# A change to a kernel

A Trainium2 kernel in raw Bass. Each change is traced through the code before it is run; then its result is given, and at the end why.

## The inputs

From the reference program:

~~~python
kernel_name = 'mk_prb_d1_jaxref_r8_a4a056'
~~~

The reference program's inputs, by name, type and shape:

~~~text
L0_attn_residual: float32 [32, 256, 128]
L0_attn_W_Q: float32 [16, 128, 64]
L0_attn_W_K: float32 [16, 128, 64]
L0_attn_W_V: float32 [16, 128, 64]
L0_attn_W_O: float32 [1024, 128]
L0_attn_b_Q: float32 [16, 64]
L0_attn_b_K: float32 [16, 64]
L0_attn_b_V: float32 [16, 64]
L0_attn_b_O: float32 [128]
L0_ffn_Wq: float32 [128, 128]
L0_ffn_routers: float32 [255, 128]
L0_ffn_leaf_keys: float32 [256, 128]
L0_ffn_leaf_values: float32 [256, 128]
L0_ffn_Wout_w: float32 [128, 128]
L0_ffn_Wout_b: float32 [128]
~~~

## The kernel

This version passes the check below. Parts that the changes do not touch are left out, as marked.

~~~python
import concourse.bass as bass
from concourse import mybir
from contextlib import ExitStack
def attention_and_tree_ffn(nc, x, wq_t, wk_t, wv, wo, bq_t, bk_t, bv, bo, ffn_wq, routers_t,
                           leaf_values_t, wout_t, wout_b, out):
    f32 = mybir.dt.float32
    f32r = mybir.dt.float32r
    ALU = mybir.AluOpType
    ACT = mybir.ActivationFunctionType
    BATCH, SEQ, DM = x.shape
    DH, HEADS, _ = wq_t.shape
    P = 128
    QT = SEQ // P
    PAIRS = HEADS // 2
    E = HEADS * DH
    NODES = routers_t.shape[1]
    LEAVES = NODES + 1
    DEPTH = LEAVES.bit_length() - 1
    LC = LEAVES // P
    SCALE = float(DH) ** -0.5
    EPS = 1e-5
    BLOCKS = 3 * P
    MASKED = -3.0e38
    VH = 512
    VQ = QT * E // VH
    PBUF = 4
    SLOTS = BATCH * PAIRS
    LOOP = 2 * PAIRS
    FIRST, START = -PAIRS, PAIRS
    TURNS = (SLOTS - START) // LOOP
    END = START + TURNS * LOOP
    T_LAG, V_LAG, O_LAG = 2, 4, 5
    SUM_SLOT = O_LAG - 1
    LAST = SLOTS + SUM_SLOT + 1
    TWOS = PAIRS // 2
    x_v = x.rearrange("b (t p) m -> b p t m", p=P)
    out_v = out.rearrange("b (t p) m -> b p t m", p=P)
    with ExitStack() as ctx:
        def sb(name, shape, dt=f32):
            return ctx.enter_context(nc.sbuf_tensor(name, shape, dt))
        def bank(name):
            return ctx.enter_context(nc.psum_tensor(name, [P, 512], f32))
        def sem(name):
            return ctx.enter_context(nc.semaphore(name))
        wqt = sb("wqt", [DH, HEADS, DM])
        wkt = sb("wkt", [DH, HEADS, DM])
        wv_f = sb("wv_f", [DM, E])
        wo_f = sb("wo_f", [P, PAIRS, DM])
        bqt = sb("bqt", [DH, HEADS])
        bkt = sb("bkt", [DH, HEADS])
        bv_b = sb("bv_b", [P, E])
        bo_b = sb("bo_b", [P, DM])
        wb_b = sb("wb_b", [P, DM])
        fwq = sb("fwq", [DM, DM])
        rt = sb("rt", [DM, LEAVES])
        lvt = sb("lvt", [DM, LEAVES])
        wot = sb("wot", [DM, DM])
        a_f = sb("a_f", [DM, HEADS, DM])
        a_hi = sb("a_hi", [DM, HEADS, DM], f32r)
        a_lo = sb("a_lo", [DM, HEADS, DM], f32r)
        wv_hi = sb("wv_hi", [DM, E], f32r)
        wv_lo = sb("wv_lo", [DM, E], f32r)
        rw_f = sb("rw_f", [DM, LEAVES])
        rw_hi = sb("rw_hi", [DM, LEAVES], f32r)
        rw_lo = sb("rw_lo", [DM, LEAVES], f32r)
        wo_hi = sb("wo_hi", [P, PAIRS, DM], f32r)
        wo_lo = sb("wo_lo", [P, PAIRS, DM], f32r)
        lw = sb("lw", [P, LC, DM])
        qbias = sb("qbias", [DM, HEADS])
        kbias_f = sb("kbias_f", [DM, HEADS])
        bqbk = sb("bqbk", [DH, HEADS])
        bqbk_sum = sb("bqbk_sum", [P, QT, HEADS])
        out_bias = sb("out_bias", [P, DM])
        ident = sb("ident", [P, P])
        ones = sb("ones", [P, P])
        mask = sb("mask", [P, BLOCKS])
# ... lines 77 to 82 left out
        eps = sb("eps", [P, QT])
# ... lines 84 to 86 left out
        xt_hi = [sb(f"xt_hi{i}", [DM, SEQ], f32r) for i in range(2)]
        xt_lo = [sb(f"xt_lo{i}", [DM, SEQ], f32r) for i in range(2)]
# ... lines 89 to 91 left out
        v_sb = [sb(f"v_sb{i}", [P, QT, E]) for i in range(2)]
# ... lines 93 to 110 left out
        ps_t = bank("ps_t")
        ps_o = bank("ps_o")
        ps_w = bank("ps_w")
        ps_x = bank("ps_x")
        loaded_qk = sem("loaded_qk")
        loaded_rest = sem("loaded_rest")
        const_set = sem("const_set")
        ident_made = sem("ident_made")
        mask_made = sem("mask_made")
        a_made = sem("a_made")
        a_kept = sem("a_kept")
        small_made = sem("small_made")
        rw_made = sem("rw_made")
        lw_made = sem("lw_made")
        lw_kept = sem("lw_kept")
        bqbk_made = sem("bqbk_made")
        setup_copied = sem("setup_copied")
        wo_made = sem("wo_made")
        setup_act = sem("setup_act")
        setup_dve = sem("setup_dve")
        waits_over = sem("waits_over")
        x_in = [sem("x_in0"), sem("x_in1")]
        stored = [sem("stored0"), sem("stored1")]
# ... lines 134 to 143 left out
        row_kept = sem("row_kept")
        row_scaled = sem("row_scaled")
        v_done = sem("v_done")
        v_kept = sem("v_kept")
        logits_done = sem("logits_done")
        tanh_made = sem("tanh_made")
# ... lines 150 to 176 left out
        def wait(eng, s, n, turn, per_turn):
            if n > 0:
                eng.wait_ge(s, count(n, turn, per_turn))
        def run(eng, slot):
            for g in range(FIRST, START):
                slot(g, None)
            with eng.Fori(0, TURNS) as turn:
                for g in range(START, START + LOOP):
                    slot(g, turn)
            for g in range(END, LAST + 1):
                slot(g, None)
        def is_pair(g):
            return 0 <= g < SLOTS
        def is_row(b):
            return 0 <= b < BATCH
        block = ctx.enter_context(nc.Block())
        @block.sync
        def _(sp):
            def load(dst, src, s):
                sp.dma_start(dst, src).then_inc(s, 16)
            def load_x(b, turn):
                wait(sp, res_made, b - 1, turn, 2)
                row = b if turn is None else turn * 2 + b
                sp.dma_start(xin[b % 2][:], x_v[bass.ds(row, 1)].rearrange("b p t m -> (b p) t m"))\
                    .then_inc(x_in[b % 2], 16)
            def store(b, turn):
                wait(sp, out_made, b + 1, turn, 2)
                row = b if turn is None else turn * 2 + b
                sp.dma_start(out_v[bass.ds(row, 1)].rearrange("b p t m -> (b p) t m"), res[b % 2][:])\
                    .then_inc(stored[b % 2], 16)
            load_x(0, None)
            load(wqt[:], wq_t, loaded_qk)
            load(wkt[:], wk_t, loaded_qk)
            load(bqt[:], bq_t, loaded_qk)
            load(bkt[:], bk_t, loaded_qk)
            load(wv_f[:].rearrange("m (h d) -> m h d", h=HEADS), wv.rearrange("h m d -> m h d"), loaded_rest)
            load(fwq[:], ffn_wq, loaded_rest)
            load(rt[:, 0:NODES], routers_t, loaded_rest)
            load(bv_b[:], bv.rearrange("h d -> (h d)")[None, :].to_broadcast([P, E]), loaded_rest)
            load_x(1, None)
            load(lvt[:], leaf_values_t, loaded_rest)
            load(wot[:], wout_t, loaded_rest)
            load(wo_f[:], wo.rearrange("(c p) m -> p c m", p=P), loaded_rest)
            load(bo_b[:], bo[None, :].to_broadcast([P, DM]), loaded_rest)
            load(wb_b[:], wout_b[None, :].to_broadcast([P, DM]), loaded_rest)
            load_x(2, None)
            turns = (BATCH - 4) // 2
            with sp.Fori(0, turns) as turn:
                for b in range(2):
                    load_x(b + 3, turn)
                    store(b, turn)
            for b in range(2 * turns, BATCH):
                if b + 3 < BATCH:
                    load_x(b + 3, None)
                store(b, None)
            for i in range(2):
                sp.wait_ge(stored[i], 16 * BATCH // 2)
        LOADS_QK, LOADS_REST = 4 * 16, 9 * 16
        a_banks = [ps_s[0], ps_s[1], ps_p[0], ps_p[1]]
        AH = 512 // DM
        @block.tensor
        def _(pe):
            def split_product(dst, lhs_hi, lhs_lo, rhs_hi, rhs_lo):
                nc.tensor.matmul(dst, lhs_hi, rhs_hi, start=True, stop=False)
                nc.tensor.matmul(dst, lhs_hi, rhs_lo, start=False, stop=False)
                return nc.tensor.matmul(dst, lhs_lo, rhs_hi, start=False, stop=True)
            pe.wait_ge(loaded_qk, LOADS_QK)
            for n, b in enumerate(a_banks):
                for h in range(AH * n, AH * n + AH):
                    last = nc.tensor.matmul(b[:, (h % AH) * DM:(h % AH + 1) * DM], wqt[:, h, :], wkt[:, h, :],
                                            start=True, stop=True)
                last.then_inc(a_made, 1)
            for h in range(HEADS):
                nc.tensor.matmul(ps_o[:, h:h + 1], wkt[:, h, :], bqt[:, h:h + 1], start=True, stop=True)
                nc.tensor.matmul(ps_o[:, HEADS + h:HEADS + h + 1], wqt[:, h, :], bkt[:, h:h + 1],
                                 start=True, stop=True)
            pe.wait_ge(const_set, 2)
            pe.wait_ge(bqbk_made, 1)
            nc.tensor.matmul(ps_o[:, 2 * HEADS:3 * HEADS], ones[0:DH, :], bqbk[:], start=True, stop=True)\
                .then_inc(small_made, 1)
            pe.wait_ge(loaded_rest, LOADS_REST)
            nc.tensor.matmul(ps_x[:, 0:LEAVES], fwq[:], rt[:], start=True, stop=True).then_inc(rw_made, 1)
            for c in range(LC):
                last = nc.tensor.matmul(ps_t[:, c * DM:(c + 1) * DM], lvt[:, c * P:(c + 1) * P], wot[:],
                                        start=True, stop=True)
            last.then_inc(lw_made, 1)
            pe.wait_ge(ident_made, 1)
            def transpose_probabilities(g, turn):
                wait(pe, p_scaled, g + 1, turn, LOOP)
                for h in range(2):
# ... lines 267 to 271 left out
            def scores(g, turn):
                wait(pe, t_split, g + 1, turn, LOOP)
                i, b = g % 2, g // PAIRS % 2
                if g == 0:
                    pe.wait_ge(a_kept, 4)
                for h in range(2):
                    wait(pe, exp_done[h], g, turn, LOOP)
                    nc.tensor.matmul(ps_s[h][:, 0:P], t_sb[i][:, h, 0:P], xt_f[b][:, 0:P], start=True, stop=True)
                    split_product(ps_s[h][:, P:BLOCKS], t_hi[i][:, h, :], t_lo[i][:, h, :],
                                  xt_hi[b][:], xt_lo[b][:]).then_inc(s_done[h], 1)
            def project(g, turn):
                b, n = g // PAIRS, g % PAIRS
                if n == 0:
                    wait(pe, xt_split, b + 1, turn, 2)
                if g == 0:
                    pe.wait_ge(lw_kept, 1)
                wait(pe, t_kept, g, turn, LOOP)
                for h in range(2):
                    last = split_product(ps_t[:, h * SEQ:(h + 1) * SEQ],
# ... lines 291 to 293 left out
            def attend(g, turn):
                b, n = g // PAIRS, g % PAIRS
                if n == 0:
                    wait(pe, v_kept, VQ * (b + 1), turn, 2 * VQ)
                if g == 0:
                    pe.wait_ge(setup_copied, 5)
                for h in range(2):
                    wait(pe, pt_kept[h], g + 2, turn, LOOP)
                wait(pe, at_split, g // 2, turn, LOOP // 2)
# ... lines 303 to 312 left out
            def project_out(g, turn):
                b, n, i = g // PAIRS, g % PAIRS, g // 2 % 2
                wait(pe, at_rounded, g // 2 + 1, turn, LOOP // 2)
                if g == 0:
                    pe.wait_ge(wo_made, 1)
                if n == 0:
                    wait(pe, out_made, b, turn, 2)
                for k, (w, at) in enumerate(((wo_hi, at_hi), (wo_lo, at_hi), (wo_hi, at_lo))):
# ... lines 321 to 327 left out
            def transpose_out(b, turn):
                wait(pe, sum_kept, b + 1, turn, 2)
                for t in range(QT):
                    last = nc.tensor.transpose(ps_w[:, t * DM:(t + 1) * DM], sum_t[:, t * P:(t + 1) * P], ident[:])
                last.then_inc(out_done, 1)
            def gate_logits(b, turn):
                wait(pe, v_kept, VQ * (b + 1), turn, 2 * VQ)
                for t in range(QT):
                    q = slice(t * P, (t + 1) * P)
                    last = split_product(ps_x[:, t * LEAVES:(t + 1) * LEAVES], xt_hi[b % 2][:, q],
                                         xt_lo[b % 2][:, q], rw_hi[:], rw_lo[:])
                last.then_inc(logits_done, 1)
            def transpose_leaves(b, turn):
                wait(pe, leaf_made, b + 1, turn, 2)
                wait(pe, tanh_made, min(b + 2, BATCH), turn, 2)
                for c in range(LC):
                    for t in range(QT):
# ... lines 345 to 347 left out
            def leaves_out(b, turn):
                wait(pe, leaft_kept, b + 1, turn, 2)
                for c in range(LC):
                    last = nc.tensor.matmul(ps_w[:, 0:SEQ], lw[:, c, :], leaf_t[:, c, :], start=False, stop=False,
                                            skip_group_check=True)
                last.then_inc(leaves_done, 1)
            def transpose_x(b, turn):
                wait(pe, xn_made, b + 1, turn, 2)
                wait(pe, leaft_kept, b - 1, turn, 2)
                if b == 0:
                    pe.wait_ge(setup_act, 1)
                for t in range(QT):
                    last = nc.tensor.transpose(ps_x[:, t * P:(t + 1) * P], xn[:, t, :], ident[:])
                last.then_inc(xt_done, 1)
            def row_bias(b, turn):
                wait(pe, xt_split, b + 1, turn, 2)
                if b == 0:
                    pe.wait_ge(setup_dve, 1)
                for t in range(QT):
                    last = nc.tensor.matmul(ps_x[:, t * HEADS:(t + 1) * HEADS], xt_f[b % 2][:, t * P:(t + 1) * P],
                                            kbias_f[:], start=True, stop=True)
                last.then_inc(row_done, 1)
            def values(b, j, turn):
                wait(pe, row_kept, b + 1, turn, 2)
                wait(pe, v_kept, VQ * b + j, turn, 2 * VQ)
                t, c = j // (E // VH), j % (E // VH)
                q = slice(t * P, (t + 1) * P)
                split_product(ps_x[:], xt_hi[b % 2][:, q], xt_lo[b % 2][:, q], wv_hi[:, c * VH:(c + 1) * VH],
                              wv_lo[:, c * VH:(c + 1) * VH]).then_inc(v_done, 1)
            def slot(g, turn):
                b, n = g // PAIRS, g % PAIRS
# ... lines 379 to 389 left out
                    transpose_x(b + 1, turn)
                if n == 3 and is_row(b + 1):
                    row_bias(b + 1, turn)
                if n >= 4 and is_row(b + 1):
                    values(b + 1, n - 4, turn)
                if (g - V_LAG) % 2 == 0 and is_pair(g - V_LAG):
                    attend(g - V_LAG, turn)
                if (g - O_LAG) % 2 == 0 and is_pair(g - O_LAG):
                    project_out(g - O_LAG, turn)
                if n == 2 and is_row(b - 1):
                    leaves_out(b - 1, turn)
                if n == SUM_SLOT and is_row(b - 1):
                    transpose_out(b - 1, turn)
            run(pe, slot)
        @block.vector
        def _(dve):
            V = nc.vector
            V.memset(rt[:, NODES:LEAVES], 0.0)
            V.memset(ones[:], 1.0).then_inc(const_set, 1)
            dve.wait_ge(loaded_qk, LOADS_QK)
            V.tensor_tensor(bqbk[:], bqt[:], bkt[:], ALU.mult).then_inc(bqbk_made, 1)
            for n, b in enumerate(a_banks):
                h = slice(AH * n, AH * n + AH)
                dve.wait_ge(a_made, n + 1)
                V.tensor_copy(a_f[:, h, :].rearrange("p h m -> p (h m)"), b[:]).then_inc(a_kept, 1)
                dve.wait_ge(a_kept, n + 1)
                V.tensor_copy(a_hi[:, h, :], a_f[:, h, :]).then_inc(setup_copied, 1)
                dve.wait_ge(setup_copied, n + 1)
                V.tensor_tensor(a_lo[:, h, :], a_f[:, h, :], a_hi[:, h, :].bitcast(f32), ALU.subtract)
            dve.wait_ge(small_made, 1)
            V.tensor_copy(qbias[:], ps_o[:, 0:HEADS])
            for t in range(QT):
                V.tensor_copy(bqbk_sum[:, t, :], ps_o[:, 2 * HEADS:3 * HEADS])
            V.tensor_copy(kbias_f[:], ps_o[:, HEADS:2 * HEADS]).then_inc(setup_copied, 1)
            dve.wait_ge(loaded_rest, LOADS_REST)
            V.tensor_tensor(out_bias[:], bo_b[:], wb_b[:], ALU.add)
            V.tensor_copy(wv_hi[:], wv_f[:]).then_inc(setup_copied, 1)
            dve.wait_ge(setup_copied, 6)
            V.tensor_tensor(wv_lo[:], wv_f[:], wv_hi[:].bitcast(f32), ALU.subtract)
            dve.wait_ge(setup_act, 1)
            V.tensor_copy(rw_hi[:], rw_f[:]).then_inc(setup_copied, 1)
            dve.wait_ge(setup_copied, 7)
            V.tensor_tensor(rw_lo[:], rw_f[:], rw_hi[:].bitcast(f32), ALU.subtract).then_inc(setup_dve, 1)
            V.tensor_copy(wo_hi[:], wo_f[:]).then_inc(setup_copied, 1)
            dve.wait_ge(setup_copied, 8)
            V.tensor_tensor(wo_lo[:], wo_f[:], wo_hi[:].bitcast(f32), ALU.subtract).then_inc(wo_made, 1)
            dve.wait_ge(mask_made, 1)
            def keep_transposed(g, turn):
                wait(dve, pt_done[0], g + 1, turn, LOOP)
                wait(dve, pv_done, g // 2 - 1, turn, LOOP // 2)
                V.tensor_copy(pt_sb[g % PBUF][:, 0, :], ps_p[0][:, 0:BLOCKS]).then_inc(pt_kept[0], 1)
# ... lines 441 to 500 left out
            def keep_xt(b, turn):
                i = b % 2
                wait(dve, xt_done, b + 1, turn, 2)
                wait(dve, s_done[1], PAIRS * (b - 1), turn, LOOP)
                V.tensor_copy(xt_f[i][:], ps_x[:, 0:SEQ]).then_inc(xt_kept, 1)
                wait(dve, xt_kept, 2 * b + 1, turn, 4)
                V.tensor_copy(xt_hi[i][:], xt_f[i][:]).then_inc(xt_kept, 1)
                wait(dve, xt_kept, 2 * b + 2, turn, 4)
                V.tensor_tensor(xt_lo[i][:], xt_f[i][:], xt_hi[i][:].bitcast(f32), ALU.subtract)\
                    .then_inc(xt_split, 1)
            def keep_row_bias(b, turn):
                i = b % 2
                wait(dve, row_done, b + 1, turn, 2)
                if b >= 2:
                    wait(dve, shift_made, 2 * PAIRS * (b - 1), turn, 2 * LOOP)
                V.tensor_tensor(row_b[:], ps_x[:, 0:QT * HEADS].rearrange("p (t h) -> p t h", t=QT),
                                bqbk_sum[:], ALU.add).then_inc(row_kept, 1)
                wait(dve, row_kept, b + 1, turn, 2)
                V.tensor_scalar(row_bs[:], row_b[:], SCALE, None, ALU.mult).then_inc(row_scaled, 1)
                wait(dve, row_scaled, 2 * b + 1, turn, 4)
                V.scalar_tensor_tensor(row_d[i][:], row_b[:], -SCALE, row_bs[:], ALU.mult, ALU.add)\
                    .then_inc(row_scaled, 1)
            def keep_values(b, j, turn):
                t, c = j // (E // VH), j % (E // VH)
                wait(dve, v_done, VQ * b + j + 1, turn, 2 * VQ)
                wait(dve, pv_done, TWOS * (b - 1), turn, 2 * TWOS)
                V.tensor_tensor(v_sb[b % 2][:, t, c * VH:(c + 1) * VH], ps_x[:], bv_b[:, c * VH:(c + 1) * VH],
                                ALU.add).then_inc(v_kept, 1)
            def split_attended(g, turn):
                i = g // 2 % 2
                wait(dve, at_rounded, g // 2 + 1, turn, LOOP // 2)
                wait(dve, wo_done, g // 2 - 1, turn, LOOP // 2)
                V.tensor_tensor(at_lo[i][:].rearrange("p j q -> p (j q)"), ps_o[:],
                                at_hi[i][:].bitcast(f32).rearrange("p j q -> p (j q)"), ALU.subtract)\
                    .then_inc(at_split, 1)
# ... lines 536 to 540 left out
            def slot(g, turn):
# ... lines 542 to 561 left out
                    keep_xt(b + 1, turn)
                if n == 3 and is_row(b + 1):
                    keep_row_bias(b + 1, turn)
                if n >= 4 and is_row(b + 1):
                    keep_values(b + 1, n - 4, turn)
            run(dve, slot)
        @block.scalar
        def _(act):
            A = nc.scalar
            act.wait_ge(rw_made, 1)
            A.activation(rw_f[:], ps_x[:, 0:LEAVES], ACT.Copy).then_inc(setup_act, 1)
            act.wait_ge(lw_made, 1)
            A.activation(lw[:].rearrange("p c m -> p (c m)"), ps_t[:, 0:LC * DM], ACT.Copy,
                         scale=float(0.5 ** DEPTH)).then_inc(lw_kept, 1)
            act.wait_ge(setup_copied, 5)
            def keep_transposed(g, h, turn):
                wait(act, pt_done[h], g + 1, turn, LOOP)
                wait(act, pv_done, g // 2 - 1, turn, LOOP // 2)
                A.activation(pt_sb[g % PBUF][:, h, :], ps_p[h][:, 0:BLOCKS], ACT.Copy).then_inc(pt_kept[h], 1)
            def exponentials(g, turn):
                i = g % 2
                wait(act, pt_done[1], g - PBUF + 1, turn, LOOP)
                wait(act, inv_made, g - 1, turn, LOOP)
                for h in range(2):
                    act.wait_ge(shift_made, count(2 * g + h + 1, turn, 2 * LOOP))
# ... lines 587 to 608 left out
            def gates(b, turn):
                wait(act, logits_done, b + 1, turn, 2)
                wait(act, branch_made, b, turn, 2)
                A.activation(th[:].rearrange("p t n -> p (t n)"), ps_x[:], ACT.Tanh, scale=0.5)\
                    .then_inc(tanh_made, 1)
            def keep_leaves(b, turn):
                wait(act, leaft_done, b + 1, turn, 2)
                wait(act, leaves_done, b, turn, 2)
                A.activation(leaf_t[:].rearrange("p c q -> p (c q)"), ps_x[:], ACT.Copy).then_inc(leaft_kept, 1)
# ... lines 618 to 630 left out
                    gates(b, turn)
                if n == 1 and is_row(b - 1):
                    keep_leaves(b - 1, turn)
            run(act, slot)
        @block.gpsimd
        def _(pool):
            G = nc.gpsimd
            G.memset(ident[:], 0.0)
            G.memset(minus_half[:], -0.5)
            G.memset(eps[:], EPS)
            G.memset(mask[:], 0.0).then_inc(const_set, 1)
            pool.wait_ge(const_set, 2)
            G.affine_select(out=ident[:], in_=ident[:], compare_op=ALU.not_equal, fill=1.0, base=0,
                            pattern=[[-1, P]], channel_multiplier=1).then_inc(ident_made, 1)
            G.affine_select(out=mask[:, 0:P], in_=mask[:, 0:P], compare_op=ALU.is_ge, fill=MASKED, base=0,
                            pattern=[[-1, P]], channel_multiplier=1)
            G.affine_select(out=mask[:, 2 * P:3 * P], in_=mask[:, 2 * P:3 * P], compare_op=ALU.is_ge,
                            fill=MASKED, base=0, pattern=[[-1, P]], channel_multiplier=1).then_inc(mask_made, 1)
            pool.wait_ge(setup_dve, 1)
            def scale_probabilities(g, turn):
                wait(pool, inv_made, g + 1, turn, LOOP)
                p, r = p_sb[g % PBUF], inv[g % 2]
                for t, (lo, hi) in enumerate(((0, P), (P, BLOCKS))):
                    last = G.tensor_tensor(p[:, :, lo:hi], p[:, :, lo:hi],
                                           r[:, :, t:t + 1].to_broadcast([P, 2, hi - lo]), ALU.mult)
                last.then_inc(p_scaled, 1)
            def reciprocal_deviation(b, turn):
                wait(pool, stats_made, b + 1, turn, 2)
                wait(pool, xn_made, b, turn, 2)
                G.tensor_tensor(var_eps[:], mv[:, :, 1], eps[:], ALU.add).then_inc(var_made, 1)
                wait(pool, var_made, b + 1, turn, 2)
                G.tensor_tensor(rstd[:], var_eps[:], minus_half[:], ALU.pow).then_inc(rstd_made, 1)
# ... lines 663 to 667 left out
            def tree_levels(b, levels, turn):
                for level in levels:
                    n = 2 ** level
                    if level == 1:
                        wait(pool, branch_made, b + 1, turn, 2)
                        parent = branch[:, :, 0, :]
                        wait(pool, leaft_done, b, turn, 2)
                    else:
                        parent = prob[level % 2][:, :, 0:n]
                        pool.wait_ge(level_made, count((DEPTH - 2) * b + level - 1, turn, 2 * (DEPTH - 2)))
                    last = G.tensor_tensor(
                        prob[(level + 1) % 2][:, :, 0:2 * n].rearrange("p t (n c) -> p t n c", c=2),
                        parent[:, :, :, None].to_broadcast([P, QT, n, 2]),
                        branch[:, :, n - 1:2 * n - 1, :], ALU.mult)
                    if level < DEPTH - 1:
                        last.then_inc(level_made, 1)
                    else:
                        last.then_inc(leaf_made, 1)
            def residual(b, turn):
                wait(pool, x_in[b % 2], 16 * (b // 2 + 1), turn, 16)
                wait(pool, xn_made, b + 1, turn, 2)
                wait(pool, stored[b % 2], 16 * (b // 2), turn, 16)
                G.tensor_tensor(res[b % 2][:], xin[b % 2][:],
                                out_bias[:, None, :].to_broadcast([P, QT, DM]), ALU.add).then_inc(res_made, 1)
            def slot(g, turn):
                b, n = g // PAIRS, g % PAIRS
# ... lines 694 to 700 left out
                    tree_levels(b, range(1, 5), turn)
                if n == 3 and is_row(b):
                    tree_levels(b, range(5, DEPTH), turn)
                if n == 7 and is_row(b + 1):
                    residual(b + 1, turn)
            run(pool, slot)
def kernel(**inputs):
    import numpy as np
    import concourse.bacc as bacc
    from concourse.bass_utils import run_bass_kernel_spmd
    def given(name):
        return np.asarray(inputs[name])
    laid_out = {
        "x": given("L0_attn_residual"),
        "wq_t": given("L0_attn_W_Q").transpose(2, 0, 1),
        "wk_t": given("L0_attn_W_K").transpose(2, 0, 1),
        "wv": given("L0_attn_W_V"),
        "wo": given("L0_attn_W_O"),
        "bq_t": given("L0_attn_b_Q").T,
        "bk_t": given("L0_attn_b_K").T,
        "bv": given("L0_attn_b_V"),
        "bo": given("L0_attn_b_O"),
        "ffn_wq": given("L0_ffn_Wq"),
# ... lines 724 to 730 left out
    for name, a in laid_out.items():
        a = np.ascontiguousarray(a)
        arrays[f"in_{name}"] = a
        args.append(nc.dram_tensor(f"in_{name}", a.shape, mybir.dt.from_np(a.dtype), kind="ExternalInput").ap())
    out = nc.dram_tensor("out", laid_out["x"].shape, mybir.dt.float32, kind="ExternalOutput").ap()
# ... lines 736 to 739 left out
~~~

## The check

Each version is built for the chip and then run in the instruction-level simulator with its race detector on. The run must end, and the outputs must be finite and agree with the reference within bounds. A version can fail by a data race, a semaphore race, a deadlock, NaN or inf, wrong values, a read of memory that it has not written, or a refusal by the build. The simulator fills memory that was never written with NaN and refuses most reads of bytes that still belong to an earlier tile. The race detector takes semaphore waits and drains, with what follows from them, as order. Queue order serves between TensorE's matmuls and transposes, except in the row-tile case below; on another engine it does not order a compute instruction's write after an earlier compute instruction's read, whatever the distance. It also counts as data races, when nothing orders them, two engines on one PSUM bank and 32-partition quadrant, reads included; two matmuls from different row tiles of one tiling mode into one bank and quadrant; and two Pool instructions in which different Q7 cores both read or both write the same 16 partitions, the cores being counted from each operand's start partition. A wait on an engine's compute instruction covers its earlier compute instructions. Most reads of SBUF or PSUM bytes last written under another tensor's name are refused, padding included.

## Change 1, to the kernel above

~~~diff
--- before.py
+++ after.py
@@ -8,7 +8,7 @@
     ALU = mybir.AluOpType
     ACT = mybir.ActivationFunctionType
     BATCH, SEQ, DM = x.shape
-    DH, HEADS, _ = wq_t.shape
+    HEADS, _, DH = wv.shape
     P = 128
     QT = SEQ // P
     PAIRS = HEADS // 2
@@ -26,7 +26,7 @@
     PBUF = 4
     SLOTS = BATCH * PAIRS
     LOOP = 2 * PAIRS
-    FIRST, START = -PAIRS, PAIRS
+    FIRST, START = -2, PAIRS
     TURNS = (SLOTS - START) // LOOP
     END = START + TURNS * LOOP
     T_LAG, V_LAG, O_LAG = 2, 4, 5
@@ -42,12 +42,12 @@
             return ctx.enter_context(nc.psum_tensor(name, [P, 512], f32))
         def sem(name):
             return ctx.enter_context(nc.semaphore(name))
-        wqt = sb("wqt", [DH, HEADS, DM])
-        wkt = sb("wkt", [DH, HEADS, DM])
+        wqt = sb("wqt", [P, PAIRS, DM])
+        wkt = sb("wkt", [P, PAIRS, DM])
         wv_f = sb("wv_f", [DM, E])
         wo_f = sb("wo_f", [P, PAIRS, DM])
-        bqt = sb("bqt", [DH, HEADS])
-        bkt = sb("bkt", [DH, HEADS])
+        bqt = sb("bqt", [P, PAIRS])
+        bkt = sb("bkt", [P, PAIRS])
         bv_b = sb("bv_b", [P, E])
         bo_b = sb("bo_b", [P, DM])
         wb_b = sb("wb_b", [P, DM])
@@ -55,12 +55,10 @@
         rt = sb("rt", [DM, LEAVES])
         lvt = sb("lvt", [DM, LEAVES])
         wot = sb("wot", [DM, DM])
-        a_f = sb("a_f", [DM, HEADS, DM])
         a_hi = sb("a_hi", [DM, HEADS, DM], f32r)
         a_lo = sb("a_lo", [DM, HEADS, DM], f32r)
         wv_hi = sb("wv_hi", [DM, E], f32r)
         wv_lo = sb("wv_lo", [DM, E], f32r)
-        rw_f = sb("rw_f", [DM, LEAVES])
         rw_hi = sb("rw_hi", [DM, LEAVES], f32r)
         rw_lo = sb("rw_lo", [DM, LEAVES], f32r)
         wo_hi = sb("wo_hi", [P, PAIRS, DM], f32r)
@@ -68,7 +66,7 @@
         lw = sb("lw", [P, LC, DM])
         qbias = sb("qbias", [DM, HEADS])
         kbias_f = sb("kbias_f", [DM, HEADS])
-        bqbk = sb("bqbk", [DH, HEADS])
+        by_head = sb("by_head", [P, 3, PAIRS, 2])
         bqbk_sum = sb("bqbk_sum", [P, QT, HEADS])
         out_bias = sb("out_bias", [P, DM])
         ident = sb("ident", [P, P])
@@ -112,22 +110,32 @@
         ps_o = bank("ps_o")
         ps_w = bank("ps_w")
         ps_x = bank("ps_x")
-        loaded_qk = sem("loaded_qk")
-        loaded_rest = sem("loaded_rest")
+        loaded_qk = [sem("loaded_qk0"), sem("loaded_qk1")]
+        loaded_biases = sem("loaded_biases")
+        loaded_ffn = sem("loaded_ffn")
+        loaded_v = sem("loaded_v")
+        loaded_leaves = sem("loaded_leaves")
+        loaded_out = sem("loaded_out")
         const_set = sem("const_set")
+        zeros_set = sem("zeros_set")
         ident_made = sem("ident_made")
         mask_made = sem("mask_made")
+        by_head_made = sem("by_head_made")
         a_made = sem("a_made")
-        a_kept = sem("a_kept")
-        small_made = sem("small_made")
+        a_rounded = sem("a_rounded")
+        a_split = sem("a_split")
+        biases_made = sem("biases_made")
+        biases_kept = sem("biases_kept")
         rw_made = sem("rw_made")
+        rw_rounded = sem("rw_rounded")
+        rw_split = sem("rw_split")
+        wv_rounded = sem("wv_rounded")
+        wv_split = sem("wv_split")
+        wo_rounded = sem("wo_rounded")
+        wo_split = sem("wo_split")
         lw_made = sem("lw_made")
         lw_kept = sem("lw_kept")
-        bqbk_made = sem("bqbk_made")
-        setup_copied = sem("setup_copied")
-        wo_made = sem("wo_made")
-        setup_act = sem("setup_act")
-        setup_dve = sem("setup_dve")
+        out_bias_made = sem("out_bias_made")
         waits_over = sem("waits_over")
         x_in = [sem("x_in0"), sem("x_in1")]
         stored = [sem("stored0"), sem("stored1")]
@@ -205,20 +213,22 @@
                 sp.dma_start(out_v[bass.ds(row, 1)].rearrange("b p t m -> (b p) t m"), res[b % 2][:])\
                     .then_inc(stored[b % 2], 16)
             load_x(0, None)
-            load(wqt[:], wq_t, loaded_qk)
-            load(wkt[:], wk_t, loaded_qk)
-            load(bqt[:], bq_t, loaded_qk)
-            load(bkt[:], bk_t, loaded_qk)
-            load(wv_f[:].rearrange("m (h d) -> m h d", h=HEADS), wv.rearrange("h m d -> m h d"), loaded_rest)
-            load(fwq[:], ffn_wq, loaded_rest)
-            load(rt[:, 0:NODES], routers_t, loaded_rest)
-            load(bv_b[:], bv.rearrange("h d -> (h d)")[None, :].to_broadcast([P, E]), loaded_rest)
+            load(bqt[:], bq_t, loaded_biases)
+            load(bkt[:], bk_t, loaded_biases)
+            for i in range(2):
+                half = slice(i * PAIRS // 2, (i + 1) * PAIRS // 2)
+                load(wqt[:, half, :], wq_t[:, half, :], loaded_qk[i])
+                load(wkt[:, half, :], wk_t[:, half, :], loaded_qk[i])
+            load(fwq[:], ffn_wq, loaded_ffn)
+            load(rt[:, 0:NODES], routers_t, loaded_ffn)
+            load(wv_f[:].rearrange("m (h d) -> m h d", h=HEADS), wv.rearrange("h m d -> m h d"), loaded_v)
+            load(bv_b[:], bv.rearrange("h d -> (h d)")[None, :].to_broadcast([P, E]), loaded_v)
             load_x(1, None)
-            load(lvt[:], leaf_values_t, loaded_rest)
-            load(wot[:], wout_t, loaded_rest)
-            load(wo_f[:], wo.rearrange("(c p) m -> p c m", p=P), loaded_rest)
-            load(bo_b[:], bo[None, :].to_broadcast([P, DM]), loaded_rest)
-            load(wb_b[:], wout_b[None, :].to_broadcast([P, DM]), loaded_rest)
+            load(lvt[:], leaf_values_t, loaded_leaves)
+            load(wot[:], wout_t, loaded_leaves)
+            load(wo_f[:], wo.rearrange("(c p) m -> p c m", p=P), loaded_out)
+            load(bo_b[:], bo[None, :].to_broadcast([P, DM]), loaded_out)
+            load(wb_b[:], wout_b[None, :].to_broadcast([P, DM]), loaded_out)
             load_x(2, None)
             turns = (BATCH - 4) // 2
             with sp.Fori(0, turns) as turn:
@@ -231,36 +241,47 @@
                 store(b, None)
             for i in range(2):
                 sp.wait_ge(stored[i], 16 * BATCH // 2)
-        LOADS_QK, LOADS_REST = 4 * 16, 9 * 16
         a_banks = [ps_s[0], ps_s[1], ps_p[0], ps_p[1]]
         AH = 512 // DM
+        def a_heads(n):
+            first = n // 2 * 2 * AH + n % 2
+            return slice(first, first + 2 * AH - 1, 2)
+        def v_bank(b):
+            return ps_w if b == 0 else ps_x
         @block.tensor
         def _(pe):
             def split_product(dst, lhs_hi, lhs_lo, rhs_hi, rhs_lo):
                 nc.tensor.matmul(dst, lhs_hi, rhs_hi, start=True, stop=False)
                 nc.tensor.matmul(dst, lhs_hi, rhs_lo, start=False, stop=False)
                 return nc.tensor.matmul(dst, lhs_lo, rhs_hi, start=False, stop=True)
-            pe.wait_ge(loaded_qk, LOADS_QK)
-            for n, b in enumerate(a_banks):
-                for h in range(AH * n, AH * n + AH):
-                    last = nc.tensor.matmul(b[:, (h % AH) * DM:(h % AH + 1) * DM], wqt[:, h, :], wkt[:, h, :],
+            def make_a(i):
+                pe.wait_ge(loaded_qk[i], 2 * 16)
+                for k in range(AH):
+                    for odd in range(2):
+                        d, n = slice(odd * DH, (odd + 1) * DH), AH * i + k
+                        last = nc.tensor.matmul(a_banks[2 * i + odd][:, k * DM:(k + 1) * DM],
+                                                wqt[d, n, :], wkt[d, n, :], start=True, stop=True)
+                        if k == AH - 1:
+                            last.then_inc(a_made, 1)
+            def make_biases():
+                pe.wait_ge(by_head_made, 1)
+                for k, w in ((0, wkt), (1, wqt)):
+                    for n in range(PAIRS):
+                        nc.tensor.matmul(ps_o[:, k * HEADS + 2 * n:k * HEADS + 2 * n + 2], w[:, n, :],
+                                         by_head[:, k, n, :], start=True, stop=True)
+                nc.tensor.matmul(ps_o[:, 2 * HEADS:3 * HEADS], ones[:], by_head[:, 2, :, :]
+                                 .rearrange("p n h -> p (n h)"), start=True, stop=True).then_inc(biases_made, 1)
+            def make_rw():
+                pe.wait_ge(const_set, 1)
+                pe.wait_ge(loaded_ffn, 2 * 16)
+                nc.tensor.matmul(ps_w[:, 0:LEAVES], fwq[:], rt[:], start=True, stop=True).then_inc(rw_made, 1)
+            def make_lw():
+                pe.wait_ge(loaded_leaves, 2 * 16)
+                pe.wait_ge(tanh_made, 1)
+                for c in range(LC):
+                    last = nc.tensor.matmul(ps_x[:, c * DM:(c + 1) * DM], lvt[:, c * P:(c + 1) * P], wot[:],
                                             start=True, stop=True)
-                last.then_inc(a_made, 1)
-            for h in range(HEADS):
-                nc.tensor.matmul(ps_o[:, h:h + 1], wkt[:, h, :], bqt[:, h:h + 1], start=True, stop=True)
-                nc.tensor.matmul(ps_o[:, HEADS + h:HEADS + h + 1], wqt[:, h, :], bkt[:, h:h + 1],
-                                 start=True, stop=True)
-            pe.wait_ge(const_set, 2)
-            pe.wait_ge(bqbk_made, 1)
-            nc.tensor.matmul(ps_o[:, 2 * HEADS:3 * HEADS], ones[0:DH, :], bqbk[:], start=True, stop=True)\
-                .then_inc(small_made, 1)
-            pe.wait_ge(loaded_rest, LOADS_REST)
-            nc.tensor.matmul(ps_x[:, 0:LEAVES], fwq[:], rt[:], start=True, stop=True).then_inc(rw_made, 1)
-            for c in range(LC):
-                last = nc.tensor.matmul(ps_t[:, c * DM:(c + 1) * DM], lvt[:, c * P:(c + 1) * P], wot[:],
-                                        start=True, stop=True)
-            last.then_inc(lw_made, 1)
-            pe.wait_ge(ident_made, 1)
+                last.then_inc(lw_made, 1)
             def transpose_probabilities(g, turn):
                 wait(pe, p_scaled, g + 1, turn, LOOP)
                 for h in range(2):
@@ -272,8 +293,6 @@
             def scores(g, turn):
                 wait(pe, t_split, g + 1, turn, LOOP)
                 i, b = g % 2, g // PAIRS % 2
-                if g == 0:
-                    pe.wait_ge(a_kept, 4)
                 for h in range(2):
                     wait(pe, exp_done[h], g, turn, LOOP)
                     nc.tensor.matmul(ps_s[h][:, 0:P], t_sb[i][:, h, 0:P], xt_f[b][:, 0:P], start=True, stop=True)
@@ -283,8 +302,8 @@
                 b, n = g // PAIRS, g % PAIRS
                 if n == 0:
                     wait(pe, xt_split, b + 1, turn, 2)
-                if g == 0:
-                    pe.wait_ge(lw_kept, 1)
+                if b == 0 and n % AH == 0:
+                    pe.wait_ge(a_split, 2 * (n // AH + 1))
                 wait(pe, t_kept, g, turn, LOOP)
                 for h in range(2):
                     last = split_product(ps_t[:, h * SEQ:(h + 1) * SEQ],
@@ -295,8 +314,6 @@
                 b, n = g // PAIRS, g % PAIRS
                 if n == 0:
                     wait(pe, v_kept, VQ * (b + 1), turn, 2 * VQ)
-                if g == 0:
-                    pe.wait_ge(setup_copied, 5)
                 for h in range(2):
                     wait(pe, pt_kept[h], g + 2, turn, LOOP)
                 wait(pe, at_split, g // 2, turn, LOOP // 2)
@@ -314,7 +331,7 @@
                 b, n, i = g // PAIRS, g % PAIRS, g // 2 % 2
                 wait(pe, at_rounded, g // 2 + 1, turn, LOOP // 2)
                 if g == 0:
-                    pe.wait_ge(wo_made, 1)
+                    pe.wait_ge(wo_split, 1)
                 if n == 0:
                     wait(pe, out_made, b, turn, 2)
                 for k, (w, at) in enumerate(((wo_hi, at_hi), (wo_lo, at_hi), (wo_hi, at_lo))):
@@ -331,7 +348,11 @@
                     last = nc.tensor.transpose(ps_w[:, t * DM:(t + 1) * DM], sum_t[:, t * P:(t + 1) * P], ident[:])
                 last.then_inc(out_done, 1)
             def gate_logits(b, turn):
-                wait(pe, v_kept, VQ * (b + 1), turn, 2 * VQ)
+                if b == 0:
+                    pe.wait_ge(rw_split, 1)
+                    pe.wait_ge(row_kept, 1)
+                else:
+                    wait(pe, v_kept, VQ * (b + 1), turn, 2 * VQ)
                 for t in range(QT):
                     q = slice(t * P, (t + 1) * P)
                     last = split_product(ps_x[:, t * LEAVES:(t + 1) * LEAVES], xt_hi[b % 2][:, q],
@@ -354,15 +375,15 @@
             def transpose_x(b, turn):
                 wait(pe, xn_made, b + 1, turn, 2)
                 wait(pe, leaft_kept, b - 1, turn, 2)
-                if b == 0:
-                    pe.wait_ge(setup_act, 1)
+                if b == 1:
+                    pe.wait_ge(lw_kept, 1)
                 for t in range(QT):
                     last = nc.tensor.transpose(ps_x[:, t * P:(t + 1) * P], xn[:, t, :], ident[:])
                 last.then_inc(xt_done, 1)
             def row_bias(b, turn):
                 wait(pe, xt_split, b + 1, turn, 2)
                 if b == 0:
-                    pe.wait_ge(setup_dve, 1)
+                    pe.wait_ge(biases_kept, 1)
                 for t in range(QT):
                     last = nc.tensor.matmul(ps_x[:, t * HEADS:(t + 1) * HEADS], xt_f[b % 2][:, t * P:(t + 1) * P],
                                             kbias_f[:], start=True, stop=True)
@@ -372,7 +393,9 @@
                 wait(pe, v_kept, VQ * b + j, turn, 2 * VQ)
                 t, c = j // (E // VH), j % (E // VH)
                 q = slice(t * P, (t + 1) * P)
-                split_product(ps_x[:], xt_hi[b % 2][:, q], xt_lo[b % 2][:, q], wv_hi[:, c * VH:(c + 1) * VH],
+                if b == 0 and j == 0:
+                    pe.wait_ge(wv_split, 1)
+                split_product(v_bank(b)[:], xt_hi[b % 2][:, q], xt_lo[b % 2][:, q], wv_hi[:, c * VH:(c + 1) * VH],
                               wv_lo[:, c * VH:(c + 1) * VH]).then_inc(v_done, 1)
             def slot(g, turn):
                 b, n = g // PAIRS, g % PAIRS
@@ -390,8 +413,12 @@
                     transpose_x(b + 1, turn)
                 if n == 3 and is_row(b + 1):
                     row_bias(b + 1, turn)
-                if n >= 4 and is_row(b + 1):
-                    values(b + 1, n - 4, turn)
+                if n >= VQ and 0 < b + 1 < BATCH:
+                    values(b + 1, n - VQ, turn)
+                if g == 1:
+                    make_lw()
+                if 0 <= g < VQ:
+                    values(0, g, None)
                 if (g - V_LAG) % 2 == 0 and is_pair(g - V_LAG):
                     attend(g - V_LAG, turn)
                 if (g - O_LAG) % 2 == 0 and is_pair(g - O_LAG):
@@ -400,40 +427,46 @@
                     leaves_out(b - 1, turn)
                 if n == SUM_SLOT and is_row(b - 1):
                     transpose_out(b - 1, turn)
+            make_a(0)
+            pe.wait_ge(ident_made, 1)
+            transpose_x(0, None)
+            make_a(1)
+            make_biases()
+            make_rw()
+            row_bias(0, None)
             run(pe, slot)
         @block.vector
         def _(dve):
             V = nc.vector
-            V.memset(rt[:, NODES:LEAVES], 0.0)
-            V.memset(ones[:], 1.0).then_inc(const_set, 1)
-            dve.wait_ge(loaded_qk, LOADS_QK)
-            V.tensor_tensor(bqbk[:], bqt[:], bkt[:], ALU.mult).then_inc(bqbk_made, 1)
-            for n, b in enumerate(a_banks):
-                h = slice(AH * n, AH * n + AH)
-                dve.wait_ge(a_made, n + 1)
-                V.tensor_copy(a_f[:, h, :].rearrange("p h m -> p (h m)"), b[:]).then_inc(a_kept, 1)
-                dve.wait_ge(a_kept, n + 1)
-                V.tensor_copy(a_hi[:, h, :], a_f[:, h, :]).then_inc(setup_copied, 1)
-                dve.wait_ge(setup_copied, n + 1)
-                V.tensor_tensor(a_lo[:, h, :], a_f[:, h, :], a_hi[:, h, :].bitcast(f32), ALU.subtract)
-            dve.wait_ge(small_made, 1)
-            V.tensor_copy(qbias[:], ps_o[:, 0:HEADS])
-            for t in range(QT):
-                V.tensor_copy(bqbk_sum[:, t, :], ps_o[:, 2 * HEADS:3 * HEADS])
-            V.tensor_copy(kbias_f[:], ps_o[:, HEADS:2 * HEADS]).then_inc(setup_copied, 1)
-            dve.wait_ge(loaded_rest, LOADS_REST)
-            V.tensor_tensor(out_bias[:], bo_b[:], wb_b[:], ALU.add)
-            V.tensor_copy(wv_hi[:], wv_f[:]).then_inc(setup_copied, 1)
-            dve.wait_ge(setup_copied, 6)
-            V.tensor_tensor(wv_lo[:], wv_f[:], wv_hi[:].bitcast(f32), ALU.subtract)
-            dve.wait_ge(setup_act, 1)
-            V.tensor_copy(rw_hi[:], rw_f[:]).then_inc(setup_copied, 1)
-            dve.wait_ge(setup_copied, 7)
-            V.tensor_tensor(rw_lo[:], rw_f[:], rw_hi[:].bitcast(f32), ALU.subtract).then_inc(setup_dve, 1)
-            V.tensor_copy(wo_hi[:], wo_f[:]).then_inc(setup_copied, 1)
-            dve.wait_ge(setup_copied, 8)
-            V.tensor_tensor(wo_lo[:], wo_f[:], wo_hi[:].bitcast(f32), ALU.subtract).then_inc(wo_made, 1)
-            dve.wait_ge(mask_made, 1)
+            def lay_biases_by_head():
+                dve.wait_ge(zeros_set, 1)
+                dve.wait_ge(loaded_biases, 2 * 16)
+                for h in range(2):
+                    d = slice(h * DH, (h + 1) * DH)
+                    V.tensor_copy(by_head[d, 0, :, h], bqt[d, :])
+                    V.tensor_copy(by_head[d, 1, :, h], bkt[d, :])
+                    last = V.tensor_tensor(by_head[d, 2, :, h], bqt[d, :], bkt[d, :], ALU.mult)
+                last.then_inc(by_head_made, 1)
+            def split_a(n):
+                h = a_heads(n)
+                dve.wait_ge(a_rounded, n + 1)
+                V.tensor_tensor(a_lo[:, h, :], a_banks[n][:].rearrange("p (h m) -> p h m", m=DM),
+                                a_hi[:, h, :].bitcast(f32), ALU.subtract)\
+                    .then_inc(a_split, 1)
+            def keep_biases():
+                dve.wait_ge(biases_made, 1)
+                V.tensor_copy(qbias[:], ps_o[:, 0:HEADS])
+                V.tensor_copy(kbias_f[:], ps_o[:, HEADS:2 * HEADS])
+                for t in range(QT):
+                    last = V.tensor_copy(bqbk_sum[:, t, :], ps_o[:, 2 * HEADS:3 * HEADS])
+                last.then_inc(biases_kept, 1)
+            def split_weights(hi, lo, exact, rounded, split):
+                dve.wait_ge(rounded, 1)
+                V.tensor_tensor(lo, exact, hi.bitcast(f32), ALU.subtract).then_inc(split, 1)
+            def split_out_weights():
+                split_weights(wo_hi[:], wo_lo[:], wo_f[:], wo_rounded, wo_split)
+                dve.wait_ge(loaded_out, 3 * 16)
+                V.tensor_tensor(out_bias[:], bo_b[:], wb_b[:], ALU.add).then_inc(out_bias_made, 1)
             def keep_transposed(g, turn):
                 wait(dve, pt_done[0], g + 1, turn, LOOP)
                 wait(dve, pv_done, g // 2 - 1, turn, LOOP // 2)
@@ -524,7 +557,7 @@
                 t, c = j // (E // VH), j % (E // VH)
                 wait(dve, v_done, VQ * b + j + 1, turn, 2 * VQ)
                 wait(dve, pv_done, TWOS * (b - 1), turn, 2 * TWOS)
-                V.tensor_tensor(v_sb[b % 2][:, t, c * VH:(c + 1) * VH], ps_x[:], bv_b[:, c * VH:(c + 1) * VH],
+                V.tensor_tensor(v_sb[b % 2][:, t, c * VH:(c + 1) * VH], v_bank(b)[:], bv_b[:, c * VH:(c + 1) * VH],
                                 ALU.add).then_inc(v_kept, 1)
             def split_attended(g, turn):
                 i = g // 2 % 2
@@ -562,18 +595,41 @@
                     keep_xt(b + 1, turn)
                 if n == 3 and is_row(b + 1):
                     keep_row_bias(b + 1, turn)
-                if n >= 4 and is_row(b + 1):
-                    keep_values(b + 1, n - 4, turn)
+                if n >= VQ and 0 < b + 1 < BATCH:
+                    keep_values(b + 1, n - VQ, turn)
+                if g == 1:
+                    split_out_weights()
+                if 0 <= g < VQ:
+                    keep_values(0, g, None)
+            V.memset(rt[:, NODES:LEAVES], 0.0)
+            V.memset(ones[:], 1.0).then_inc(const_set, 1)
+            row_stats(0, None)
+            lay_biases_by_head()
+            normalize(0, None)
+            keep_xt(0, None)
+            for n in range(len(a_banks)):
+                split_a(n)
+            keep_biases()
+            keep_row_bias(0, None)
+            split_weights(rw_hi[:], rw_lo[:], ps_w[:, 0:LEAVES], rw_rounded, rw_split)
+            split_weights(wv_hi[:], wv_lo[:], wv_f[:], wv_rounded, wv_split)
+            dve.wait_ge(mask_made, 1)
             run(dve, slot)
         @block.scalar
         def _(act):
             A = nc.scalar
-            act.wait_ge(rw_made, 1)
-            A.activation(rw_f[:], ps_x[:, 0:LEAVES], ACT.Copy).then_inc(setup_act, 1)
-            act.wait_ge(lw_made, 1)
-            A.activation(lw[:].rearrange("p c m -> p (c m)"), ps_t[:, 0:LC * DM], ACT.Copy,
-                         scale=float(0.5 ** DEPTH)).then_inc(lw_kept, 1)
-            act.wait_ge(setup_copied, 5)
+            def round_a(n):
+                h = a_heads(n)
+                act.wait_ge(a_made, n + 1)
+                A.activation(a_hi[:, h, :], a_banks[n][:].rearrange("p (h m) -> p h m", m=DM), ACT.Copy)\
+                    .then_inc(a_rounded, 1)
+            def keep_lw():
+                act.wait_ge(lw_made, 1)
+                A.activation(lw[:].rearrange("p c m -> p (c m)"), ps_x[:, 0:LC * DM], ACT.Copy,
+                             scale=float(0.5 ** DEPTH)).then_inc(lw_kept, 1)
+            def round_out_weights():
+                act.wait_ge(loaded_out, 3 * 16)
+                A.activation(wo_hi[:], wo_f[:], ACT.Copy).then_inc(wo_rounded, 1)
             def keep_transposed(g, h, turn):
                 wait(act, pt_done[h], g + 1, turn, LOOP)
                 wait(act, pv_done, g // 2 - 1, turn, LOOP // 2)
@@ -631,22 +687,36 @@
                     gates(b, turn)
                 if n == 1 and is_row(b - 1):
                     keep_leaves(b - 1, turn)
+                if g == 0:
+                    round_out_weights()
+                if g == 1:
+                    keep_lw()
+            for n in range(len(a_banks)):
+                round_a(n)
+            act.wait_ge(rw_made, 1)
+            A.activation(rw_hi[:], ps_w[:, 0:LEAVES], ACT.Copy).then_inc(rw_rounded, 1)
+            act.wait_ge(loaded_v, 2 * 16)
+            A.activation(wv_hi[:], wv_f[:], ACT.Copy).then_inc(wv_rounded, 1)
+            act.wait_ge(biases_kept, 1)
             run(act, slot)
         @block.gpsimd
         def _(pool):
             G = nc.gpsimd
             G.memset(ident[:], 0.0)
             G.memset(minus_half[:], -0.5)
-            G.memset(eps[:], EPS)
-            G.memset(mask[:], 0.0).then_inc(const_set, 1)
+            G.memset(eps[:], EPS).then_inc(const_set, 1)
+            G.memset(by_head[:], 0.0).then_inc(zeros_set, 1)
             pool.wait_ge(const_set, 2)
             G.affine_select(out=ident[:], in_=ident[:], compare_op=ALU.not_equal, fill=1.0, base=0,
                             pattern=[[-1, P]], channel_multiplier=1).then_inc(ident_made, 1)
-            G.affine_select(out=mask[:, 0:P], in_=mask[:, 0:P], compare_op=ALU.is_ge, fill=MASKED, base=0,
-                            pattern=[[-1, P]], channel_multiplier=1)
-            G.affine_select(out=mask[:, 2 * P:3 * P], in_=mask[:, 2 * P:3 * P], compare_op=ALU.is_ge,
-                            fill=MASKED, base=0, pattern=[[-1, P]], channel_multiplier=1).then_inc(mask_made, 1)
-            pool.wait_ge(setup_dve, 1)
+            def make_mask():
+                G.memset(mask[:], 0.0).then_inc(zeros_set, 1)
+                pool.wait_ge(zeros_set, 2)
+                G.affine_select(out=mask[:, 0:P], in_=mask[:, 0:P], compare_op=ALU.is_ge, fill=MASKED, base=0,
+                                pattern=[[-1, P]], channel_multiplier=1)
+                G.affine_select(out=mask[:, 2 * P:3 * P], in_=mask[:, 2 * P:3 * P], compare_op=ALU.is_ge,
+                                fill=MASKED, base=0, pattern=[[-1, P]], channel_multiplier=1)\
+                    .then_inc(mask_made, 1)
             def scale_probabilities(g, turn):
                 wait(pool, inv_made, g + 1, turn, LOOP)
                 p, r = p_sb[g % PBUF], inv[g % 2]
@@ -686,6 +756,8 @@
             def residual(b, turn):
                 wait(pool, x_in[b % 2], 16 * (b // 2 + 1), turn, 16)
                 wait(pool, xn_made, b + 1, turn, 2)
+                if b == 0:
+                    pool.wait_ge(out_bias_made, 1)
                 wait(pool, stored[b % 2], 16 * (b // 2), turn, 16)
                 G.tensor_tensor(res[b % 2][:], xin[b % 2][:],
                                 out_bias[:, None, :].to_broadcast([P, QT, DM]), ALU.add).then_inc(res_made, 1)
@@ -701,8 +773,12 @@
                     tree_levels(b, range(1, 5), turn)
                 if n == 3 and is_row(b):
                     tree_levels(b, range(5, DEPTH), turn)
-                if n == 7 and is_row(b + 1):
+                if g == 4:
+                    residual(0, None)
+                if n == 7 and 0 < b + 1 < BATCH:
                     residual(b + 1, turn)
+            reciprocal_deviation(0, None)
+            make_mask()
             run(pool, slot)
 def kernel(**inputs):
     import numpy as np
@@ -710,14 +786,20 @@
     from concourse.bass_utils import run_bass_kernel_spmd
     def given(name):
         return np.asarray(inputs[name])
+    def by_pairs(w):
+        heads, model, dims = w.shape
+        return w.transpose(0, 2, 1).reshape(heads // 2, 2 * dims, model).transpose(1, 0, 2)
+    def bias_by_pairs(b):
+        heads, dims = b.shape
+        return b.reshape(heads // 2, 2 * dims).T
     laid_out = {
         "x": given("L0_attn_residual"),
-        "wq_t": given("L0_attn_W_Q").transpose(2, 0, 1),
-        "wk_t": given("L0_attn_W_K").transpose(2, 0, 1),
+        "wq_t": by_pairs(given("L0_attn_W_Q")),
+        "wk_t": by_pairs(given("L0_attn_W_K")),
         "wv": given("L0_attn_W_V"),
         "wo": given("L0_attn_W_O"),
-        "bq_t": given("L0_attn_b_Q").T,
-        "bk_t": given("L0_attn_b_K").T,
+        "bq_t": bias_by_pairs(given("L0_attn_b_Q")),
+        "bk_t": bias_by_pairs(given("L0_attn_b_K")),
         "bv": given("L0_attn_b_V"),
         "bo": given("L0_attn_b_O"),
         "ffn_wq": given("L0_ffn_Wq"),
~~~

### Trace

**1. The diff in order.**
- Shapes: `HEADS, _, DH = wv.shape`; `FIRST = -2`; `wqt`, `wkt` become `[P, PAIRS, DM]`, `bqt`, `bkt` `[P, PAIRS]`; `a_f`, `rw_f`, `bqbk` go; `by_head` comes.
- Semaphores: loads are split by group; `zeros_set`, `by_head_made`, `a_rounded`, `a_split`, `biases_*`, `rw_*`, `wv_*`, `wo_*`, `out_bias_made` replace `setup_*`.
- Sync: loads regrouped, q/k in two halves.
- TensorE: `make_a`, `make_biases`, `make_rw` (`ps_w`), `make_lw` (`ps_x`, slot 1); row 0 values go to `ps_w` in slots 0 to 3; several `g == 0` waits move.
- VectorE and ScalarE: rounding moves to ScalarE, subtraction stays on VectorE; new prologues.
- Pool: mask made later; `residual(0)` in slot 4.
- Host: weights and biases laid out by pairs.

**2. Sizes and layout.** Four banks of `AH = 512 // DM` heads, two heads per 128 partitions, and transposes by `ident` fit DM=128, DH=64, HEADS=16, PAIRS=8, SEQ=256, QT=2, VQ=4, LEAVES=256. `by_pairs` gives (16,64,128) → (8,128,128) → (128,8,128), so partition 64·odd+d of pair n is head 2n+odd. The biases become (128,8) likewise. The halves are pairs 0:4 and 4:8. SBUF shrinks: `a_f` 8 KiB and `rw_f` 1 KiB go, `wqt` and `wkt` halve, and `by_head` is 192 bytes.

**3. Do the heads of `a` land where they are read?** `make_a(i)` writes pair `AH*i+k`, head 8i+2k+odd, to bank 2i+odd, columns 128k. `a_heads(0)` is 0,2,4,6; `a_heads(1)` is `slice(1, 8, 2)`; `a_heads(2)` is 8..14 and `a_heads(3)` 9..15. They match. `a_made` reaches n+1 when bank n is full, as matmuls complete in order.

**4. Do row tiles share a bank?** Partitions 0:64 and 64:128 are different row tiles. Odd 0 writes only `ps_s[0]` or `ps_p[0]`, odd 1 only `ps_s[1]` or `ps_p[1]`. Both operands start at the same partition, 0 or 64, which the Trainium skill's TensorE page allows as a tile position. Later full-height writes come behind a semaphore, since ScalarE and VectorE read these banks: `row_bias(0)` waits `biases_kept` 1, raised on VectorE after all four `split_a`, each after `a_rounded`. That covers every matmul and read of those banks before any slot starts.

**5. Splitting `a`.** ScalarE reads bank n and writes `a_hi`; VectorE waits `a_rounded` n+1, then reads bank n. The two never touch one bank together. Each VectorE instruction has one PSUM input. `project` for pairs 0 to 3 waits `a_split` 2, for 4 to 7 waits 4: right heads.

**6. Biases.** `by_head` is zeroed by Pool (`zeros_set` 1); VectorE waits that and both bias loads (32), then fills rows 0:64 in column h=0 and 64:128 in h=1. Its two-input multiply starts both inputs in the same quadrant. The matmul over 128 rows gives column 2n+h only that head's sum; k=0 pairs `wkt` with bq, k=1 `wqt` with bk, as before. `ones` was set earlier on VectorE than `by_head_made`. `keep_row_bias(0)` reads `bqbk_sum` written on its own engine: is it ordered? It waits `row_done` 1, whose matmul followed `biases_kept`. Closed.

**7. `const_set` with two sources.** Pool (`eps`) and VectorE (`ones`) each add one. Can `pe.wait_ge(const_set, 1)` in `make_rw` be met by Pool alone, leaving `rt`'s last column unset? TensorE has already passed `pe.wait_ge(ident_made, 1)`, and Pool raises that after `pool.wait_ge(const_set, 2)`. Both increments precede the wait, so the memset of `rt` is ordered and no increment is left concurrent with the wait. Pool's `ident`, `minus_half` and `eps` are covered by the same wait of 2.

**8. The prologue for deadlock.** TensorE: `make_a(0)`, ident, `transpose_x(0)` needing `xn_made` 1. VectorE gives it after `row_stats(0)`, the bias layout and Pool's `reciprocal_deviation(0)`, which Pool runs before `make_mask`. `keep_xt(0)` then needs `xt_done` 1. TensorE goes on to `make_a(1)`, biases, rw; ScalarE rounds as banks fill; VectorE splits, raises `biases_kept`; `row_bias(0)` goes. Then `rw_rounded`, `wv_rounded` follow `rw_made` and `loaded_v`. No cycle. The bodies of `row_stats` and `normalize` are partly left out.

**9. `ps_w` in row 0.** `make_rw` writes it, ScalarE and then VectorE read it. Does `values(0, 0)` overwrite it early? It waits `wv_split` 1, later on VectorE's queue than the rw subtraction. `values(0, j)` waits `v_kept` j; `keep_values(0, j)` waits `v_done` j+1. `bv_b` is covered through `wv_rounded`, which follows `loaded_v` 32. `project_out(0)` comes in slot 5, after `attend(0)` in slot 4 waited `v_kept` 4. `attend(0)` may write `ps_o` since `biases_kept` was passed. `values(1, 0)` in slot 4 waits `v_kept` 4 and uses `ps_x`.

**10. `ps_x` in row 0.** `transpose_x(0)` → `keep_xt` → `row_bias(0)` after `xt_split` 1 → `gate_logits(0)` after `row_kept` 1 → `gates(0)` → `make_lw` after `tanh_made` 1 → `keep_lw` → `transpose_x(1)` after `lw_kept` 1. Every handover has a wait. `leaves_out(0)` comes after that `lw_kept`, so dropping it from `project` loses nothing.

**11. Is `transpose_x(1)` queued after `make_lw`?** Were it in slot 1 or earlier it would stand before `make_lw` and wait for ever. The condition is in the left-out lines of `slot`. The printed neighbours are `keep_leaves` at n=1, whose `leaft_kept` the transpose needs, and `row_bias` at n=3; slot 2 fits them. It stays a residual uncertainty, as does `gate_logits(0)`'s slot, which must not follow slot 1.

**12. Slots -2 and -1.** These are n=6,7 of b=-1. `values`, `keep_values` and `residual` are now gated by `0 < b + 1`, so row 0 is not done twice. The n≤3 work is replaced by the prologue calls. In the loop g is 8..23, b is 1 and 2, so no `b == 0` or `g == 1` branch and no `v_bank(0)` enters it; the lag pattern is unchanged.

**13. Output weights and residual.** ScalarE rounds `wo_f` at the end of slot 0 after `loaded_out` 48; VectorE waits `wo_rounded` in slot 1; `project_out(0)` waits `wo_split`. The `wo_rounded` wait in VectorE's slot 1 needs only ScalarE's slot 0. `residual(0)` in Pool slot 4 waits `out_bias_made`, raised in VectorE slot 1. `load_x(2)` waits `res_made` 1, but all weight loads are issued before it, so nothing earlier is blocked. `residual(1)` follows in slot 7, keeping the order of `res_made`.

**14. Pool mask.** `zeros_set` 2 is waited before the selects, all operands start at partition 0, and VectorE waits `mask_made` before its slots.

**15. Weighing.** No printed line leaves a fault. The riskiest new access is the reuse of `ps_w` by row 0's values, closed by `pe.wait_ge(wv_split, 1)` and `attend`'s `v_kept` wait. The unseen slot of `transpose_x` and the two-source `const_set` are the remaining doubts. The forecast is a pass.

Verdict before the run: it passes the check (chance of passing: 82 in 100).

### Result

The version passed the check.

## Why change 1 passed

A near version failed with a data race:

~~~text
PsumBankConflict: PSUM bank conflict (core 0): PE WRITE(ps_s0) and the earlier PE WRITE(ps_s0) both use PSUM bank 0, partitions 0-31, and nothing orders them: the earlier instruction is PE instruction #1 and engine PE is only synchronized with PE instructions through #0. PSUM collision: two Tensor Engine matmuls from different row tiles (stationary operands at SBUF partitions 0 and 64, tiling mode 64x128) write the same PSUM bank quadrant (partitions 0-127 and 0-127) without ordering. The PE array runs different row tiles of one tiling mode concurrently; on trn2 this is NRT error 1004 (PSUM_COLLISION) at 4 or more fp32 columns per matmul and silently wrong sums at 1-2 columns.
[cut]
~~~

From that version to this one (the hunks that bear on the fault; 2 others are left out):

~~~diff
--- before.py
+++ after.py
@@ -244,4 +244,7 @@
         a_banks = [ps_s[0], ps_s[1], ps_p[0], ps_p[1]]
         AH = 512 // DM
+        def a_heads(n):
+            first = n // 2 * 2 * AH + n % 2
+            return slice(first, first + 2 * AH - 1, 2)
         def v_bank(b):
             return ps_w if b == 0 else ps_x
@@ -252,11 +255,13 @@
                 nc.tensor.matmul(dst, lhs_hi, rhs_lo, start=False, stop=False)
                 return nc.tensor.matmul(dst, lhs_lo, rhs_hi, start=False, stop=True)
-            def make_a(n):
-                pe.wait_ge(loaded_qk[n // 2], 2 * 16)
-                for h in range(AH * n, AH * n + AH):
-                    d = slice(h % 2 * DH, (h % 2 + 1) * DH)
-                    last = nc.tensor.matmul(a_banks[n][:, (h % AH) * DM:(h % AH + 1) * DM],
-                                            wqt[d, h // 2, :], wkt[d, h // 2, :], start=True, stop=True)
-                last.then_inc(a_made, 1)
+            def make_a(i):
+                pe.wait_ge(loaded_qk[i], 2 * 16)
+                for k in range(AH):
+                    for odd in range(2):
+                        d, n = slice(odd * DH, (odd + 1) * DH), AH * i + k
+                        last = nc.tensor.matmul(a_banks[2 * i + odd][:, k * DM:(k + 1) * DM],
+                                                wqt[d, n, :], wkt[d, n, :], start=True, stop=True)
+                        if k == AH - 1:
+                            last.then_inc(a_made, 1)
             def make_biases():
                 pe.wait_ge(by_head_made, 1)
@@ -446,8 +449,8 @@
                 last.then_inc(by_head_made, 1)
             def split_a(n):
-                h = slice(AH * n, AH * n + AH)
+                h = a_heads(n)
                 dve.wait_ge(a_rounded, n + 1)
-                V.tensor_tensor(a_lo[:, h, :].rearrange("p h m -> p (h m)"), a_banks[n][:],
-                                a_hi[:, h, :].bitcast(f32).rearrange("p h m -> p (h m)"), ALU.subtract)\
+                V.tensor_tensor(a_lo[:, h, :], a_banks[n][:].rearrange("p (h m) -> p h m", m=DM),
+                                a_hi[:, h, :].bitcast(f32), ALU.subtract)\
                     .then_inc(a_split, 1)
             def keep_biases():
@@ -617,7 +620,7 @@
             A = nc.scalar
             def round_a(n):
-                h = slice(AH * n, AH * n + AH)
+                h = a_heads(n)
                 act.wait_ge(a_made, n + 1)
-                A.activation(a_hi[:, h, :].rearrange("p h m -> p (h m)"), a_banks[n][:], ACT.Copy)\
+                A.activation(a_hi[:, h, :], a_banks[n][:].rearrange("p (h m) -> p h m", m=DM), ACT.Copy)\
                     .then_inc(a_rounded, 1)
             def keep_lw():
~~~

The place most likely to break is `make_a`, where the 128 partitions of `wqt` and `wkt` now hold two heads and each matmul contracts over 64 of them. Even heads have their stationary operand at partition 0, odd heads at 64, so neighbouring matmuls run on different row tiles. The Trainium skill's PSUM page says different row tiles may not access one bank at the same time and that software must keep them apart; issue order does not.

This version sends each row tile to its own bank: `a_banks[2 * i + odd][:, k * DM:(k + 1) * DM]`. Bank 2i takes only `odd` 0, bank 2i+1 only `odd` 1. `a_heads(n)` then steps by 2, so `round_a` and `split_a` put bank n's columns on the right heads.

The near version filled `a_banks[n]` with consecutive heads under `d = slice(h % 2 * DH, (h % 2 + 1) * DH)`. Its message names a write and an earlier one, PE instruction #1, both to `ps_s0`, with stationary operands at partitions 0 and 64 in tiling mode 64x128: two consecutive heads in one bank with no wait between them. The page and the message agree, and the page measured the collision on trn2.

Later full-height writes to these banks come after `row_bias(0, None)` has waited `biases_kept`, which VectorE raises after every `split_a`.

The trace in hindsight. The forecast was right. Step 4 decided it: each row tile has its own pair of banks, and later writes wait `biases_kept`. Step 3 confirms the head order: `slice(1, 8, 2)` gives 1, 3, 5, 7. Step 11 rested on the left-out condition for `transpose_x`, inferring slot 2 from its neighbours; the slots of `gate_logits`, `row_stats` and `normalize` were also unseen. The pass settles the doubt that these deadlock, and shows the two-source `const_set` drew no semaphore race, as step 7 argued from `ident_made`.

To carry over. When a change packs two half-height contractions into the partitions of one tensor, check that matmuls of one tiling mode starting at partitions 0 and 64 write different PSUM banks or quadrants, or have a semaphore wait or an explicit drain between them, and that the code reading the banks follows the new column order.
